# A change to a kernel

A Trainium2 kernel in Tile for eight cores. Each change is traced through the code before it is run; then its result is given, and at the end why.

## The inputs

From the reference program:

~~~python
kernel_name = 'mk_xattn_ffn_d1_seqx_r2_d04bd8'
~~~

The reference program's inputs, by name, type and shape, before any split over the cores:

~~~text
x: bfloat16 [4, 2048, 512]
ctx_768: bfloat16 [4, 77, 384]
L0_xattn_Wq: bfloat16 [512, 512]
L0_xattn_bq: bfloat16 [512]
L0_xattn_Wk: bfloat16 [384, 512]
L0_xattn_bk: bfloat16 [512]
L0_xattn_Wv: bfloat16 [384, 512]
L0_xattn_bv: bfloat16 [512]
L0_xattn_Wo: bfloat16 [512, 512]
L0_xattn_bo: bfloat16 [512]
L0_ffn_expert_embeddings: bfloat16 [8, 512]
L0_ffn_first_linear: bfloat16 [8, 1024, 512]
L0_ffn_second_linear: bfloat16 [8, 512, 1024]
~~~

## The kernel

This version passes the check below.

~~~python
import concourse.bass as bass
from concourse import mybir
from concourse.libnrt import CoreAddress, get_dma_mask_from_physical, logical_to_physical_core_id
BF = mybir.dt.bfloat16
F32 = mybir.dt.float32
I32 = mybir.dt.int32
A = mybir.AluOpType
AF = mybir.ActivationFunctionType
AX = mybir.AxisListType
G8 = [list(range(8))]
NT = 8
CAP = 160
Q = CAP // 16
SK = 77
BIG = 1.0e6
EPS = 1e-5
def input_shard_spec():
    return {}
def kernel(tc, ins, outs):
    nc = tc.nc
    V, S, P, T = nc.vector, nc.scalar, nc.gpsimd, nc.tensor
    x = ins["x"][:, :, :].rearrange("b s d -> (b s) d")
    out = outs[0][:, :, :].rearrange("b s d -> (b s) d")
    xv = x.rearrange("(c p r) d -> r p c d", p=128, r=8)
    ov = out.rearrange("(c p r) d -> c p r d", p=128, r=8)
    pid = nc.partition_id()
    sb = nc.dram_tensor("h_send", [8 * CAP, 512], BF, kind="Internal")
    yb = nc.dram_tensor("y_recv", [8 * CAP, 512], BF, kind="Internal")
    keep = tc.alloc_tile_pool(name="keep", bufs=1)
    attn = tc.alloc_tile_pool(name="attn", bufs=1)
    work = tc.alloc_tile_pool(name="work", bufs=2)
    xt = keep.tile([128, NT, 512], BF, name="xt")
    ctx = attn.tile([128, 3, 384], BF, name="ctx")
    ctxf = ins["ctx_768"][:, :, :].rearrange("b s d -> (b s) d")
    brow = attn.tile([16, 128], BF, name="brow")
    borow = attn.tile([1, 512], BF, name="borow")
    wk = attn.tile([128, 3, 512], BF, name="wk")
    wv = attn.tile([128, 3, 512], BF, name="wv")
    wq = attn.tile([128, 4, 512], BF, name="wq")
    wo = attn.tile([128, 4, 512], BF, name="wo")
    emb = attn.tile([8, 512], BF, name="emb")
    w1r = attn.tile([128, 8, 512], BF, name="w1r")
    w2r = attn.tile([128, 4, 1024], BF, name="w2r")
    for b in range(3):
        n = min(128, 308 - b * 128)
        nc.sync.dma_start(out=ctx[0:n, b, :], in_=ctxf[b * 128 : b * 128 + n, :])
    nc.sync.dma_start(out=wk[:], in_=ins["L0_xattn_Wk"][:, :].rearrange("(k p) d -> p k d", p=128))
    nc.sync.dma_start(out=xt[:, 0:2, :], in_=xv[bass.ds(pid, 1), :, 0:2, :].rearrange("o p c d -> (o p) c d"))
    nc.sync.dma_start(out=wq[:], in_=ins["L0_xattn_Wq"][:, :].rearrange("(k p) d -> p k d", p=128))
    for i, nm in enumerate(["bq", "bk", "bv", "bo"]):
        nc.scalar.dma_start(out=brow[4 * i : 4 * i + 4, :], in_=ins["L0_xattn_" + nm][:].rearrange("(g p) -> g p", p=128))
    nc.scalar.dma_start(out=borow[:], in_=ins["L0_xattn_bo"][:].rearrange("(o d) -> o d", o=1))
    nc.scalar.dma_start(out=emb[:], in_=ins["L0_ffn_expert_embeddings"][:, :])
    nc.sync.dma_start(out=wv[:], in_=ins["L0_xattn_Wv"][:, :].rearrange("(k p) d -> p k d", p=128))
    nc.sync.dma_start(out=wo[:], in_=ins["L0_xattn_Wo"][:, :].rearrange("(k p) d -> p k d", p=128))
    for b in range(1, 4):
        nc.sync.dma_start(
            out=xt[:, 2 * b : 2 * b + 2, :], in_=xv[bass.ds(pid, 1), :, 2 * b : 2 * b + 2, :].rearrange("o p c d -> (o p) c d")
        )
    nc.sync.dma_start(
        out=w1r[:], in_=ins["L0_ffn_first_linear"][bass.ds(pid, 1), :, :].rearrange("o (t p) h -> p (o t) h", p=128)
    )
    nc.sync.dma_start(
        out=w2r[:], in_=ins["L0_ffn_second_linear"][bass.ds(pid, 1), :, :].rearrange("o (t p) i -> p (o t) i", p=128)
    )
    ident = keep.tile([128, 128], BF, name="ident")
    V.memset(ident[:], 0.0)
    P.affine_select(out=ident[:], in_=ident[:], pattern=[[-1, 128]], compare_op=A.not_equal, fill=1.0, base=0, channel_multiplier=1)
    lst = keep.tile([128, 128], BF, name="lst")
    V.memset(lst[:], 1.0)
    P.affine_select(out=lst[:], in_=lst[:], pattern=[[1, 128]], compare_op=A.is_gt, fill=0.0, base=0, channel_multiplier=-1)
    ones = keep.tile([128, 128], BF, name="ones")
    V.memset(ones[:], 1.0)
    band = keep.tile([128, 16], F32, name="band")
    V.memset(band[:], 0.0)
    P.affine_select(out=band[:], in_=band[:], pattern=[[1, 16]], compare_op=A.not_equal, fill=1.0, base=-8, channel_multiplier=0)
    ohp = keep.tile([128, 8], F32, name="ohp")
    V.tensor_copy(out=ohp[:], in_=band[:, bass.ds(8 - pid, 8)])
    ecap_i = keep.tile([128, 8], I32, name="ecap_i")
    P.iota(ecap_i[:], pattern=[[CAP, 8]], base=0, channel_multiplier=0)
    ecap = keep.tile([128, 8], F32, name="ecap")
    V.tensor_copy(out=ecap[:], in_=ecap_i[:])
    ind = keep.tile([128, 3, 4], BF, name="ind")
    V.memset(ind[:], 1.0)
    P.affine_select(out=ind[:], in_=ind[:], pattern=[[128, 3], [-96, 4]], compare_op=A.is_ge, fill=0.0, base=0, channel_multiplier=1)
    P.affine_select(out=ind[:], in_=ind[:], pattern=[[-128, 3], [96, 4]], compare_op=A.is_ge, fill=0.0, base=SK - 1, channel_multiplier=-1)
    zt = keep.tile([128, Q, 512], BF, name="zt")
    P.memset(zt[:], 0.0)
    nc.scalar.dma_start(out=sb[:, :].rearrange("(p q) d -> p q d", p=128), in_=zt[:])
    yt = keep.tile([128, NT, 2, 512], BF, name="yt")
    P.memset(yt[:], 0.0)
    KB = attn.tile([128, 4, 4, 384], BF, name="KB")
    V.memset(KB[:], 0.0)
    VB = attn.tile([128, 4, 3, 4, 132], BF, name="VB")
    V.memset(VB[:], 0.0)
    psA = tc.alloc_tile_pool(name="psA", bufs=1, space=bass.MemoryType.PSUM)
    def pt():
        return psA.tile([128, 4, 128], BF, name="t", tag="t", bufs=1)
    def pm():
        return psA.tile([128, 512], F32, name="m", tag="m", bufs=2)
    def pr():
        return psA.tile([128, 2, 8], F32, name="r", tag="r", bufs=1)
    bcol = attn.tile([128, 16], F32, name="bcol")
    t = pt()
    T.transpose(t[:, 0, 0:16], brow[:], ident[0:16, 0:16])
    V.tensor_copy(out=bcol[:], in_=t[:, 0, 0:16])
    ET = attn.tile([128, 4, 8], BF, name="ET")
    t = pt()
    for k in range(4):
        T.transpose(t[:, k, 0:8], emb[:, k * 128 : (k + 1) * 128], ident[0:8, 0:8])
    V.tensor_copy(out=ET[:], in_=t[:, :, 0:8])
    ctxT = attn.tile([128, 3, 384], BF, name="ctxT")
    for b in range(3):
        n = min(128, 308 - b * 128)
        t = pt()
        for k in range(3):
            T.transpose(t[:, k, 0:n], ctx[0:n, b, k * 128 : (k + 1) * 128], ident[0:n, 0:n])
        S.copy(out=ctxT[:, :, b * 128 : b * 128 + n], in_=t[:, 0:3, 0:n])
    for g in range(4):
        m = pm()
        for k in range(3):
            T.matmul(m[:, 0:308], lhsT=wk[:, k, g * 128 : (g + 1) * 128], rhs=ctxT[:, k, 0:308], start=k == 0, stop=k == 2)
        for h in range(4):
            r = slice(32 * h, 32 * h + 32)
            V.tensor_scalar(
                out=KB[r, :, g, 96 * h : 96 * h + SK],
                in0=m[r, 0:308].rearrange("p (b s) -> p b s", b=4),
                scalar1=bcol[r, 4 + g : 5 + g],
                scalar2=None,
                op0=A.add,
            )
    for j in range(3):
        for b in range(4):
            V.tensor_copy(out=VB[:, b, j, :, 128:132], in_=ind[:, j : j + 1, :].to_broadcast([128, 4, 4]))
    VSEG = [(0, 0, 77, 0, 0), (1, 0, 32, 0, 96), (1, 32, 64, 1, 0), (1, 64, 77, 1, 32), (2, 0, 64, 1, 64), (2, 64, 77, 2, 0), (3, 0, 32, 2, 32), (3, 32, 64, 2, 64), (3, 64, 77, 2, 96)]
    def build_v(b):
        m = pm()
        for k in range(3):
            T.matmul(m[0:SK, :], lhsT=ctxT[:, k, b * SK : (b + 1) * SK], rhs=wv[:, k, :], start=k == 0, stop=k == 2)
        mv4 = m[:, :].rearrange("p (g h d) -> p g h d", g=4, h=4)
        for i, (h, k0, k1, j, p0) in enumerate(VSEG):
            o = VB[p0 : p0 + k1 - k0, b, j, :, 32 * h : 32 * h + 32]
            S.copy(out=o, in_=mv4[k0:k1, :, h, :])
    build_v(0)
    woT = attn.tile([128, 4, 512], BF, name="woT")
    for k in range(4):
        t = pt()
        for d in range(4):
            T.transpose(t[:, d, :], wo[:, k, d * 128 : (d + 1) * 128], ident[:])
        S.copy(out=woT[:, :, k * 128 : (k + 1) * 128], in_=t[:])
    woE = attn.tile([128, 2, 4, 8], BF, name="woE")
    m = pm()
    for k in range(4):
        for d in range(4):
            T.matmul(m[:, k * 8 : k * 8 + 8], lhsT=woT[:, d, k * 128 : (k + 1) * 128], rhs=ET[:, d, :], start=d == 0, stop=d == 3)
    mE = m[:, 0:32].rearrange("p (k e) -> p k e", k=4)
    V.tensor_copy(out=woE[:, 0], in_=mE)
    V.tensor_tensor(out=woE[:, 1], in0=mE, in1=woE[:, 0], op=A.subtract)
    bvb = attn.tile([128, 8, 128], BF, name="bvb")
    V.tensor_copy(out=bvb[:], in_=bcol[:, 8:16].unsqueeze(2).to_broadcast([128, 8, 128]))
    bob = attn.tile([128, 512], F32, name="bob")
    m = pm()
    for k in range(4):
        T.matmul(m[:], lhsT=bvb[:, k, :], rhs=wo[:, k, :], start=k == 0, stop=False)
    T.matmul(m[:], lhsT=ones[0:1, :], rhs=borow[:], start=False, stop=True)
    V.tensor_copy(out=bob[:], in_=m[:])
    ebs = attn.tile([128, 2, 8], F32, name="ebs")
    m = pm()
    for k in range(4):
        T.matmul(m[:, 0:8], lhsT=bvb[:, k, :], rhs=woE[:, 0, k, :], start=k == 0, stop=False)
        T.matmul(m[:, 0:8], lhsT=bvb[:, k, :], rhs=woE[:, 1, k, :], start=False, stop=False)
        T.matmul(m[:, 0:8], lhsT=bvb[:, 4 + k, :], rhs=ET[:, k, :], start=False, stop=k == 3)
    V.tensor_copy(out=ebs[:, 0, :], in_=m[:, 0:8])
    m = pm()
    for k in range(4):
        T.matmul(m[:, 0:8], lhsT=ones[:], rhs=ET[:, k, :], start=k == 0, stop=k == 3)
    V.tensor_scalar(out=ebs[:, 1, :], in0=m[:, 0:8], scalar1=-1.0, scalar2=None, op0=A.mult)
    mk = keep.tile([128, NT, 8], BF, name="mk")
    oh1 = keep.tile([128, NT, 8], F32, name="oh1")
    oh2 = keep.tile([128, NT, 8], F32, name="oh2")
    tb = keep.tile([128, NT, 8], F32, name="tb")
    wts = keep.tile([128, NT, 2], F32, name="wts")
    idxi = keep.tile([128, NT, 2], I32, name="idxi")
    x1 = keep.tile([128, NT, 512], F32, name="x1")
    cum = keep.tile([128, NT, 8], BF, name="cum")
    V.memset(cum[:, 0, :], 0.0)
    epst = keep.tile([128, 1], F32, name="epst")
    V.memset(epst[:], EPS)
    def rsqrt(o, m):
        ln = work.tile([128, 2], F32, name="ln", tag="ln")
        S.activation(out=ln[:], in_=m[:, :, 1], func=AF.Ln, bias=epst[:])
        S.activation(out=o[:], in_=ln[:], func=AF.Exp, scale=-0.5)
    def bc(ap, n=8):
        return ap.unsqueeze(2).to_broadcast([128, 2, n])
    def be(ap):
        return ap.unsqueeze(1).to_broadcast([128, 2, 8])
    for b in range(4):
        if b:
            build_v(b)
        cs = slice(2 * b, 2 * b + 2)
        xT = work.tile([128, 4, 256], BF, name="xT")
        xnT = work.tile([128, 4, 256], BF, name="xnT")
        st = work.tile([128, 2, 6], F32, name="st")
        mv = work.tile([128, 2, 2], F32, name="mv")
        rstd = work.tile([128, 2], F32, name="rstd")
        xn = work.tile([128, 2, 512], BF, name="xn")
        xb = work.tile([128, 2, 512], F32, name="xb")
        for i in range(2):
            c = 2 * b + i
            V.bn_stats(out=st[:, i, :], in_=xt[:, c, :])
            V.bn_aggr(out=mv[:, i, :], in_=st[:, i, :])
        rsqrt(rstd, mv)
        for i in range(2):
            c = 2 * b + i
            t = pt()
            for k in range(4):
                T.transpose(t[:, k, :], xt[:, c, k * 128 : (k + 1) * 128], ident[:])
            S.copy(out=xT[:, :, i * 128 : (i + 1) * 128], in_=t[:])
            V.tensor_scalar(out=xn[:, i, :], in0=xt[:, c, :], scalar1=mv[:, i, 0:1], scalar2=rstd[:, i : i + 1], op0=A.subtract, op1=A.mult)
            t = pt()
            for k in range(4):
                T.transpose(t[:, k, :], xn[:, i, k * 128 : (k + 1) * 128], ident[:])
            V.tensor_copy(out=xnT[:, :, i * 128 : (i + 1) * 128], in_=t[:])
            P.tensor_tensor(out=xb[:, i, :], in0=xt[:, c, :], in1=bob[:], op=A.add)
        qT = work.tile([128, 4, 256], BF, name="qT")
        for gp in range(2):
            m = pm()
            for gg in range(2):
                g = 2 * gp + gg
                for k in range(4):
                    T.matmul(m[:, gg * 256 : gg * 256 + 256], lhsT=wq[:, k, g * 128 : (g + 1) * 128], rhs=xnT[:, k, :], start=k == 0, stop=k == 3)
            for gg in range(2):
                g = 2 * gp + gg
                S.activation(out=qT[:, g, :], in_=m[:, gg * 256 : gg * 256 + 256], func=AF.Identity, bias=bcol[:, g : g + 1])
        PT = work.tile([128, 12, 256], BF, name="PT")
        for s2 in range(6):
            s = psA.tile([128, 2, 256], F32, name="s", tag="s", bufs=2)
            for u in range(2):
                g, j = divmod(2 * s2 + u, 3)
                T.matmul(s[:, u, :], lhsT=KB[:, b, g, j * 128 : (j + 1) * 128], rhs=qT[:, g, :], start=True, stop=True)
            S.activation(out=PT[:, 2 * s2 : 2 * s2 + 2, :], in_=s[:], func=AF.Exp, scale=32 ** -0.5)
        L = pr()
        st2 = work.tile([128, 2, 6], F32, name="st2")
        mv2 = work.tile([128, 2, 2], F32, name="mv2")
        rstd2 = work.tile([128, 2], F32, name="rstd2")
        for i in range(2):
            c = 2 * b + i
            o = psA.tile([128, 2, 512], F32, name="o", tag="o", bufs=1)
            for g in range(4):
                oo = o[:, g // 2, (g % 2) * 132 : (g % 2) * 132 + 132]
                for j in range(3):
                    T.matmul(oo, lhsT=PT[:, 3 * g + j, i * 128 : (i + 1) * 128], rhs=VB[:, b, j, g, :], start=j == 0, stop=j == 2)
            rs = work.tile([128, 4, 4], F32, name="rs")
            on = work.tile([128, 512], BF, name="on")
            for gp in range(2):
                ov4 = o[:, gp, 0:264].rearrange("p (g w) -> p g w", g=2)
                V.reciprocal(out=rs[:, 2 * gp : 2 * gp + 2, :], in_=ov4[:, :, 128:132])
                V.tensor_tensor(
                    out=on[:, gp * 256 : gp * 256 + 256].rearrange("p (g h d) -> p g h d", g=2, h=4),
                    in0=ov4[:, :, 0:128].rearrange("p g (h d) -> p g h d", h=4),
                    in1=rs[:, 2 * gp : 2 * gp + 2, :].unsqueeze(3).to_broadcast([128, 2, 4, 32]),
                    op=A.mult,
                )
            t = pt()
            for k in range(4):
                T.transpose(t[:, k, :], on[:, k * 128 : (k + 1) * 128], ident[:])
            oT = work.tile([128, 4, 128], BF, name="oT")
            S.copy(out=oT[:], in_=t[:])
            m = pm()
            for k in range(4):
                T.matmul(m[:], lhsT=oT[:, k, :], rhs=wo[:, k, :], start=k == 0, stop=k == 3)
            for k in range(4):
                T.matmul(L[:, i, :], lhsT=xT[:, k, i * 128 : (i + 1) * 128], rhs=ET[:, k, :], start=k == 0, stop=False)
                T.matmul(L[:, i, :], lhsT=oT[:, k, :], rhs=woE[:, 0, k, :], start=False, stop=False)
                T.matmul(L[:, i, :], lhsT=oT[:, k, :], rhs=woE[:, 1, k, :], start=False, stop=k == 3)
            V.tensor_tensor(out=x1[:, c, :], in0=m[:], in1=xb[:, i, :], op=A.add)
            V.bn_stats(out=st2[:, i, :], in_=x1[:, c, :])
            V.bn_aggr(out=mv2[:, i, :], in_=st2[:, i, :])
        rsqrt(rstd2, mv2)
        hh = work.tile([128, 2, 512], BF, name="hh")
        for i in range(2):
            c = 2 * b + i
            V.tensor_scalar(out=hh[:, i, :], in0=x1[:, c, :], scalar1=mv2[:, i, 0:1], scalar2=rstd2[:, i : i + 1], op0=A.subtract, op1=A.mult)
        d = work.tile([128, 2, 8], F32, name="d")
        d2 = work.tile([128, 2, 8], F32, name="d2")
        mx = work.tile([128, 2, 4], F32, name="mx")
        V.tensor_tensor(out=d[:], in0=L[:], in1=be(ebs[:, 0, :]), op=A.add)
        V.tensor_tensor(out=d2[:], in0=be(ebs[:, 1, :]), in1=bc(mv2[:, :, 0]), op=A.mult)
        V.tensor_tensor(out=d[:], in0=d[:], in1=d2[:], op=A.add)
        V.tensor_tensor(out=d[:], in0=d[:], in1=bc(rstd2[:]), op=A.mult)
        V.tensor_reduce(out=mx[:, :, 0], in_=d[:], axis=AX.X, op=A.max)
        V.tensor_tensor(out=oh1[:, cs, :], in0=d[:], in1=bc(mx[:, :, 0]), op=A.is_equal)
        V.scalar_tensor_tensor(out=d2[:], in0=oh1[:, cs, :], scalar=-1e30, in1=d[:], op0=A.mult, op1=A.add)
        V.tensor_reduce(out=mx[:, :, 1], in_=d2[:], axis=AX.X, op=A.max)
        V.tensor_tensor(out=oh2[:, cs, :], in0=d2[:], in1=bc(mx[:, :, 1]), op=A.is_equal)
        V.tensor_tensor(out=mx[:, :, 2], in0=mx[:, :, 1], in1=mx[:, :, 0], op=A.subtract)
        ex = work.tile([128, 2], F32, name="ex")
        S.activation(out=ex[:], in_=mx[:, :, 2], func=AF.Exp)
        V.tensor_scalar(out=mx[:, :, 3], in0=ex[:], scalar1=1.0, scalar2=None, op0=A.add)
        V.reciprocal(out=wts[:, cs, 0], in_=mx[:, :, 3])
        V.tensor_tensor(out=wts[:, cs, 1], in0=ex[:], in1=wts[:, cs, 0], op=A.mult)
        v2 = work.tile([128, 2], F32, name="v2")
        V.tensor_scalar(out=v2[:], in0=wts[:, cs, 1], scalar1=0.0, scalar2=None, op0=A.is_gt)
        V.tensor_tensor(out=oh2[:, cs, :], in0=oh2[:, cs, :], in1=bc(v2[:]), op=A.mult)
        V.tensor_tensor(out=mk[:, cs, :], in0=oh1[:, cs, :], in1=oh2[:, cs, :], op=A.add)
        for i in range(2):
            c = 2 * b + i
            if c + 1 < NT:
                V.tensor_tensor(out=cum[:, c + 1, :], in0=cum[:, c, :], in1=mk[:, c, :], op=A.add)
        pos = pr()
        for i in range(2):
            c = 2 * b + i
            T.matmul(pos[:, i, :], lhsT=lst[:], rhs=mk[:, c, :], start=True, stop=False)
            T.matmul(pos[:, i, :], lhsT=ones[:], rhs=cum[:, c, :], start=False, stop=True)
        V.tensor_scalar(out=d2[:], in0=pos[:], scalar1=float(CAP), scalar2=BIG, op0=A.is_ge, op1=A.mult)
        V.tensor_tensor(out=tb[:, cs, :], in0=pos[:], in1=be(ecap[:]), op=A.add)
        V.tensor_tensor(out=tb[:, cs, :], in0=tb[:, cs, :], in1=d2[:], op=A.add)
        idf = work.tile([128, 2, 2], F32, name="idf")
        V.tensor_tensor(out=d[:], in0=oh1[:, cs, :], in1=tb[:, cs, :], op=A.mult)
        V.tensor_reduce(out=idf[:, :, 0], in_=d[:], axis=AX.X, op=A.add)
        V.tensor_tensor(out=d[:], in0=oh2[:, cs, :], in1=tb[:, cs, :], op=A.mult)
        V.tensor_reduce(out=idf[:, :, 1], in_=d[:], axis=AX.X, op=A.add)
        V.tensor_scalar(out=v2[:], in0=v2[:], scalar1=-BIG, scalar2=BIG, op0=A.mult, op1=A.add)
        V.tensor_tensor(out=idf[:, :, 1], in0=idf[:, :, 1], in1=v2[:], op=A.add)
        V.tensor_copy(out=idxi[:, cs, :], in_=idf[:])
        for i in range(2):
            c = 2 * b + i
            for k in range(2):
                P.indirect_dma_start(
                    out=sb[:, :],
                    out_offset=bass.IndirectOffsetOnAxis(ap=idxi[:, c, k : k + 1], axis=0),
                    in_=hh[:, i, :],
                    in_offset=None,
                    bounds_check=8 * CAP - 1,
                    oob_is_err=False,
                )
    w1T = keep.tile([128, 4, 1024], BF, name="w1T")
    w2T = keep.tile([128, 8, 512], BF, name="w2T")
    for it in range(8):
        t = pt()
        for k in range(4):
            T.transpose(t[:, k, :], w1r[:, it, k * 128 : (k + 1) * 128], ident[:])
        (V.tensor_copy if it % 2 else S.copy)(out=w1T[:, :, it * 128 : (it + 1) * 128], in_=t[:])
    for ht in range(4):
        for ip in range(2):
            t = pt()
            for k in range(4):
                T.transpose(t[:, k, :], w2r[:, ht, (4 * ip + k) * 128 : (4 * ip + k + 1) * 128], ident[:])
            (V.tensor_copy if ip else S.copy)(out=w2T[:, 4 * ip : 4 * ip + 4, ht * 128 : (ht + 1) * 128], in_=t[:])
    mg = keep.tile([128, 8, 64], BF, name="mg")
    rvh = keep.tile([128, Q, 512], BF, name="rvh")
    with tc.collective(replica_groups=G8, shared_outs=[mg[:], rvh[:]], sems=2) as cc:
        inc = cc.remote_dma_broadcast_einops(
            mg[:], mk[:].rearrange("p c e -> p (c e)"), remote_sem=cc.sems[0], repeat="R p f -> S p R f"
        )
        inc2 = cc.remote_dma_broadcast_einops(
            rvh[:], sb[:, :], remote_sem=cc.sems[1], rearrange="R (S q a) d -> S (R a) q d", sizes={"S": 8, "q": Q, "a": 16}
        )
        cc.wait_inc(cc.sems[0], inc, acquire=[mg[:]])
        cc.wait_inc(cc.sems[1], inc2, acquire=[rvh[:]])
    psA.release()
    work.release()
    attn.release()
    ffn = tc.alloc_tile_pool(name="ffn", bufs=1)
    psB = tc.alloc_tile_pool(name="psB", bufs=1, space=bass.MemoryType.PSUM)
    hsT = ffn.tile([128, 4, Q * 128], BF, name="hsT")
    ysb = ffn.tile([128, Q, 512], BF, name="ysb")
    for q in range(Q):
        t = psB.tile([128, 4, 128], BF, name="t2", tag="t2", bufs=2)
        for k in range(4):
            T.transpose(t[:, k, :], rvh[:, q, k * 128 : (k + 1) * 128], ident[:])
        (V.tensor_copy if q % 2 else S.copy)(out=hsT[:, :, q * 128 : (q + 1) * 128], in_=t[:])
    for q0 in range(0, Q, 4):
        nq = min(4, Q - q0)
        it = ffn.tile([128, 8, 512], BF, name="it", tag="it", bufs=2)
        for mi in range(8):
            m = psB.tile([128, 512], F32, name="m1", tag="m1", bufs=3)
            for k in range(4):
                T.matmul(m[:, 0 : nq * 128], lhsT=w1T[:, k, mi * 128 : (mi + 1) * 128], rhs=hsT[:, k, q0 * 128 : (q0 + nq) * 128], start=k == 0, stop=k == 3)
            if mi % 2:
                V.tensor_scalar(out=it[:, mi, 0 : nq * 128], in0=m[:, 0 : nq * 128], scalar1=0.0, scalar2=None, op0=A.max)
            else:
                S.activation(out=it[:, mi, 0 : nq * 128], in_=m[:, 0 : nq * 128], func=AF.Relu)
        for q in range(q0, q0 + nq):
            m = psB.tile([128, 512], F32, name="m2", tag="m2", bufs=3)
            for mi in range(8):
                T.matmul(m[:], lhsT=it[:, mi, (q - q0) * 128 : (q - q0 + 1) * 128], rhs=w2T[:, mi, :], start=mi == 0, stop=mi == 7)
            (V.tensor_copy if q % 2 else S.copy)(out=ysb[:, q, :], in_=m[:])
    e_r = ffn.tile([128, 9, 64], F32, name="e_r")
    V.memset(e_r[:, 0, :], 0.0)
    for r in range(8):
        V.tensor_tensor(out=e_r[:, r + 1, :], in0=e_r[:, r, :], in1=mg[:, r, :], op=A.add)
    sbf = ffn.tile([128, 64], BF, name="sbf")
    V.tensor_copy(out=sbf[:], in_=e_r[:, 8, :])
    crun = ffn.tile([128, NT, 8], BF, name="crun")
    V.memset(crun[:, 0, :], 0.0)
    for c in range(NT - 1):
        V.tensor_tensor(out=crun[:, c + 1, :], in0=crun[:, c, :], in1=sbf[:, c * 8 : c * 8 + 8], op=A.add)
    gp_ = psB.tile([128, 512], F32, name="m2", tag="m2", bufs=3)
    T.matmul(gp_[:, 0:64], lhsT=lst[:], rhs=sbf[:], start=True, stop=False)
    T.matmul(gp_[:, 0:64], lhsT=ones[:], rhs=crun[:].rearrange("p c e -> p (c e)"), start=False, stop=True)
    V.tensor_tensor(out=e_r[:, 0:8, :], in0=e_r[:, 0:8, :], in1=gp_[:, 0:64].unsqueeze(1).to_broadcast([128, 8, 64]), op=A.add)
    kp = ffn.tile([128, 8, 64], BF, name="kp")
    V.scalar_tensor_tensor(out=kp[:], in0=e_r[:, 0:8, :], scalar=1024.0, in1=mg[:], op0=A.is_lt, op1=A.mult)
    kt = psB.tile([128, 512], F32, name="m2", tag="m2", bufs=3)
    T.matmul(kt[:], lhsT=ones[:], rhs=kp[:].rearrange("p r f -> p (r f)"), start=True, stop=True)
    kre = ffn.tile([128, 8, 8], F32, name="kre")
    V.tensor_reduce(out=kre[:], in_=kt[:].rearrange("p (r c e) -> p r e c", r=8, c=8), axis=AX.X, op=A.add)
    ksel = ffn.tile([128, 8, 8], F32, name="ksel")
    lim = ffn.tile([128, 8], F32, name="lim")
    V.tensor_tensor(out=ksel[:], in0=kre[:], in1=ohp[:].unsqueeze(2).to_broadcast([128, 8, 8]), op=A.mult)
    V.tensor_reduce(out=lim[:], in_=ksel[:].rearrange("p r e -> p e r"), axis=AX.X, op=A.add)
    V.tensor_tensor(out=lim[:], in0=lim[:], in1=ecap[:], op=A.add)
    cmp = ffn.tile([128, NT, 8], F32, name="cmp")
    kw = ffn.tile([128, NT, 2], F32, name="kw")
    cm2 = ffn.tile([128, NT, 8], F32, name="cm2")
    V.tensor_tensor(out=cmp[:], in0=tb[:], in1=lim[:].unsqueeze(1).to_broadcast([128, NT, 8]), op=A.is_lt)
    V.tensor_tensor(out=cm2[:], in0=cmp[:], in1=oh1[:], op=A.mult)
    V.tensor_reduce(out=kw[:, :, 0], in_=cm2[:], axis=AX.X, op=A.add)
    V.tensor_tensor(out=cm2[:], in0=cmp[:], in1=oh2[:], op=A.mult)
    V.tensor_reduce(out=kw[:, :, 1], in_=cm2[:], axis=AX.X, op=A.add)
    V.tensor_tensor(out=kw[:], in0=kw[:], in1=wts[:], op=A.mult)
    with tc.collective(replica_groups=G8, shared_outs=[yb[:, :]], sems=1) as cc:
        inc = cc.remote_dma_broadcast_einops(
            yb[:, :], ysb[:], remote_sem=cc.sems[0], rearrange="R (S a) q d -> S (R q a) d", sizes={"S": 8, "q": Q, "a": 16}
        )
        cc.wait_inc(cc.sems[0], inc, acquire=[yb[:, :]])
    z = ffn.tile([128, NT, 512], BF, name="z")
    ob = ffn.tile([128, NT, 7, 512], BF, name="ob")
    for c in range(NT):
        for k in range(2):
            P.indirect_dma_start(
                out=yt[:, c, k, :],
                out_offset=None,
                in_=yb[:, :],
                in_offset=bass.IndirectOffsetOnAxis(ap=idxi[:, c, k : k + 1], axis=0),
                bounds_check=8 * CAP - 1,
                oob_is_err=False,
            )
        f = ffn.tile([128, 512], F32, name="f", tag="f", bufs=2)
        V.scalar_tensor_tensor(out=f[:], in0=yt[:, c, 0, :], scalar=kw[:, c, 0:1], in1=x1[:, c, :], op0=A.mult, op1=A.add)
        V.scalar_tensor_tensor(out=z[:, c, :], in0=yt[:, c, 1, :], scalar=kw[:, c, 1:2], in1=f[:], op0=A.mult, op1=A.add)
    with tc.collective(replica_groups=G8, shared_outs=[ob[:]], sems=8) as cc:
        for arm in tc.SwitchCoreId([mybir.EngineType.Pool]):
            r = arm.logical % 8
            base = arm.logical - r
            tgt = logical_to_physical_core_id(base, arm.node_id_4)
            tp = CoreAddress.from_physical(tgt)
            if r:
                mask = get_dma_mask_from_physical(arm.pa.phys, tgt)
                for c in range(NT):
                    cc.remote_dma(ob[:, c, r - 1, :], z[:, c, :], remote_sem=cc.sems[c], pid=tp.pnc, routing_id=tp.rid, dma_engine_mask=mask)
            else:
                cc.wait_entry_barrier(synchronizes=[])
                n = sum(
                    bin(get_dma_mask_from_physical(logical_to_physical_core_id(base + s, arm.node_id_4), tgt)).count("1")
                    for s in range(1, 8)
                )
                for c in range(NT):
                    cc.wait_inc(cc.sems[c], n, acquire=[ob[:, c]])
    for c in range(NT):
        nc.scalar.dma_start(out=ov[c][:, 0, :], in_=z[:, c, :], cond=(pid == 0))
        nc.sync.dma_start(out=ov[c][:, 1:8, :], in_=ob[:, c], cond=(pid == 0))
    psB.release()
    ffn.release()
    keep.release()
~~~

## The check

Each version is built for the chip and then run in the instruction-level simulator with its race detector on. The run must end, and the outputs must be finite and agree with the reference within bounds. A version can fail by a data race, a semaphore race, a deadlock, NaN or inf, wrong values, a read of memory that it has not written, or a refusal by the build. The simulator fills memory that was never written with NaN and refuses most reads of bytes that still belong to an earlier tile. Tile gives a tile its slot at its first write; tiles of one tag take their slots in the order in which the code first writes them, while other ready work may be reordered; a deadlock over slots is found when the kernel is built. The race detector takes semaphore waits and drains, with what follows from them, as order. Queue order serves between TensorE's matmuls and transposes, except in the row-tile case below; on another engine it does not order a compute instruction's write after an earlier compute instruction's read, whatever the distance. It also counts as data races, when nothing orders them, two engines on one PSUM bank and 32-partition quadrant, reads included; two matmuls from different row tiles of one tiling mode into one bank and quadrant; and two Pool instructions in which different Q7 cores both read or both write the same 16 partitions, the cores being counted from each operand's start partition. A wait on an engine's compute instruction covers its earlier compute instructions. Most reads of SBUF or PSUM bytes last written under another tensor's name are refused, padding included.

## Change 1, to the kernel above

~~~diff
--- before.py
+++ after.py
@@ -29,6 +29,7 @@
     keep = tc.alloc_tile_pool(name="keep", bufs=1)
     attn = tc.alloc_tile_pool(name="attn", bufs=1)
     work = tc.alloc_tile_pool(name="work", bufs=2)
+    S.preload_act_table_set("natural_log_exp_and_others")
     xt = keep.tile([128, NT, 512], BF, name="xt")
     ctx = attn.tile([128, 3, 384], BF, name="ctx")
     ctxf = ins["ctx_768"][:, :, :].rearrange("b s d -> (b s) d")
@@ -95,11 +96,10 @@
     V.memset(VB[:], 0.0)
     psA = tc.alloc_tile_pool(name="psA", bufs=1, space=bass.MemoryType.PSUM)
     def pt():
-        return psA.tile([128, 4, 128], BF, name="t", tag="t", bufs=1)
+        return psA.tile([128, 4, 128], BF, name="t", tag="t", bufs=4)
     def pm():
-        return psA.tile([128, 512], F32, name="m", tag="m", bufs=2)
-    def pr():
-        return psA.tile([128, 2, 8], F32, name="r", tag="r", bufs=1)
+        return psA.tile([128, 512], F32, name="m", tag="m", bufs=3)
+    rl = psA.tile([128, 2, NT, 8], F32, name="rl")
     bcol = attn.tile([128, 16], F32, name="bcol")
     t = pt()
     T.transpose(t[:, 0, 0:16], brow[:], ident[0:16, 0:16])
@@ -137,10 +137,12 @@
         m = pm()
         for k in range(3):
             T.matmul(m[0:SK, :], lhsT=ctxT[:, k, b * SK : (b + 1) * SK], rhs=wv[:, k, :], start=k == 0, stop=k == 2)
-        mv4 = m[:, :].rearrange("p (g h d) -> p g h d", g=4, h=4)
+        vs = work.tile([SK, 512], BF, name="vs", tag="vs")
+        S.copy(out=vs[:], in_=m[0:SK, :])
+        mv4 = vs[:].rearrange("p (g h d) -> p g h d", g=4, h=4)
         for i, (h, k0, k1, j, p0) in enumerate(VSEG):
             o = VB[p0 : p0 + k1 - k0, b, j, :, 32 * h : 32 * h + 32]
-            S.copy(out=o, in_=mv4[k0:k1, :, h, :])
+            P.tensor_copy(out=o, in_=mv4[k0:k1, :, h, :])
     build_v(0)
     woT = attn.tile([128, 4, 512], BF, name="woT")
     for k in range(4):
@@ -234,30 +236,29 @@
                 S.activation(out=qT[:, g, :], in_=m[:, gg * 256 : gg * 256 + 256], func=AF.Identity, bias=bcol[:, g : g + 1])
         PT = work.tile([128, 12, 256], BF, name="PT")
         for s2 in range(6):
-            s = psA.tile([128, 2, 256], F32, name="s", tag="s", bufs=2)
+            s = pm()[:].rearrange("p (u f) -> p u f", u=2)
             for u in range(2):
                 g, j = divmod(2 * s2 + u, 3)
                 T.matmul(s[:, u, :], lhsT=KB[:, b, g, j * 128 : (j + 1) * 128], rhs=qT[:, g, :], start=True, stop=True)
-            S.activation(out=PT[:, 2 * s2 : 2 * s2 + 2, :], in_=s[:], func=AF.Exp, scale=32 ** -0.5)
-        L = pr()
+            S.activation(out=PT[:, 2 * s2 : 2 * s2 + 2, :], in_=s, func=AF.Exp, scale=32 ** -0.5)
+        L = rl[:, 0, cs, :]
         st2 = work.tile([128, 2, 6], F32, name="st2")
         mv2 = work.tile([128, 2, 2], F32, name="mv2")
         rstd2 = work.tile([128, 2], F32, name="rstd2")
         for i in range(2):
             c = 2 * b + i
-            o = psA.tile([128, 2, 512], F32, name="o", tag="o", bufs=1)
-            for g in range(4):
-                oo = o[:, g // 2, (g % 2) * 132 : (g % 2) * 132 + 132]
-                for j in range(3):
-                    T.matmul(oo, lhsT=PT[:, 3 * g + j, i * 128 : (i + 1) * 128], rhs=VB[:, b, j, g, :], start=j == 0, stop=j == 2)
             rs = work.tile([128, 4, 4], F32, name="rs")
             on = work.tile([128, 512], BF, name="on")
             for gp in range(2):
-                ov4 = o[:, gp, 0:264].rearrange("p (g w) -> p g w", g=2)
-                V.reciprocal(out=rs[:, 2 * gp : 2 * gp + 2, :], in_=ov4[:, :, 128:132])
+                o = psA.tile([128, 2, 132], F32, name="o", tag="o", bufs=2)
+                for gg in range(2):
+                    g = 2 * gp + gg
+                    for j in range(3):
+                        T.matmul(o[:, gg, :], lhsT=PT[:, 3 * g + j, i * 128 : (i + 1) * 128], rhs=VB[:, b, j, g, :], start=j == 0, stop=j == 2)
+                V.reciprocal(out=rs[:, 2 * gp : 2 * gp + 2, :], in_=o[:, :, 128:132])
                 V.tensor_tensor(
                     out=on[:, gp * 256 : gp * 256 + 256].rearrange("p (g h d) -> p g h d", g=2, h=4),
-                    in0=ov4[:, :, 0:128].rearrange("p g (h d) -> p g h d", h=4),
+                    in0=o[:, :, 0:128].rearrange("p g (h d) -> p g h d", h=4),
                     in1=rs[:, 2 * gp : 2 * gp + 2, :].unsqueeze(3).to_broadcast([128, 2, 4, 32]),
                     op=A.mult,
                 )
@@ -284,7 +285,7 @@
         d = work.tile([128, 2, 8], F32, name="d")
         d2 = work.tile([128, 2, 8], F32, name="d2")
         mx = work.tile([128, 2, 4], F32, name="mx")
-        V.tensor_tensor(out=d[:], in0=L[:], in1=be(ebs[:, 0, :]), op=A.add)
+        V.tensor_tensor(out=d[:], in0=L, in1=be(ebs[:, 0, :]), op=A.add)
         V.tensor_tensor(out=d2[:], in0=be(ebs[:, 1, :]), in1=bc(mv2[:, :, 0]), op=A.mult)
         V.tensor_tensor(out=d[:], in0=d[:], in1=d2[:], op=A.add)
         V.tensor_tensor(out=d[:], in0=d[:], in1=bc(rstd2[:]), op=A.mult)
@@ -307,13 +308,13 @@
             c = 2 * b + i
             if c + 1 < NT:
                 V.tensor_tensor(out=cum[:, c + 1, :], in0=cum[:, c, :], in1=mk[:, c, :], op=A.add)
-        pos = pr()
+        pos = rl[:, 1, cs, :]
         for i in range(2):
             c = 2 * b + i
             T.matmul(pos[:, i, :], lhsT=lst[:], rhs=mk[:, c, :], start=True, stop=False)
             T.matmul(pos[:, i, :], lhsT=ones[:], rhs=cum[:, c, :], start=False, stop=True)
-        V.tensor_scalar(out=d2[:], in0=pos[:], scalar1=float(CAP), scalar2=BIG, op0=A.is_ge, op1=A.mult)
-        V.tensor_tensor(out=tb[:, cs, :], in0=pos[:], in1=be(ecap[:]), op=A.add)
+        V.tensor_scalar(out=d2[:], in0=pos, scalar1=float(CAP), scalar2=BIG, op0=A.is_ge, op1=A.mult)
+        V.tensor_tensor(out=tb[:, cs, :], in0=pos, in1=be(ecap[:]), op=A.add)
         V.tensor_tensor(out=tb[:, cs, :], in0=tb[:, cs, :], in1=d2[:], op=A.add)
         idf = work.tile([128, 2, 2], F32, name="idf")
         V.tensor_tensor(out=d[:], in0=oh1[:, cs, :], in1=tb[:, cs, :], op=A.mult)
@@ -427,40 +428,38 @@
         cc.wait_inc(cc.sems[0], inc, acquire=[yb[:, :]])
     z = ffn.tile([128, NT, 512], BF, name="z")
     ob = ffn.tile([128, NT, 7, 512], BF, name="ob")
-    for c in range(NT):
-        for k in range(2):
-            P.indirect_dma_start(
-                out=yt[:, c, k, :],
-                out_offset=None,
-                in_=yb[:, :],
-                in_offset=bass.IndirectOffsetOnAxis(ap=idxi[:, c, k : k + 1], axis=0),
-                bounds_check=8 * CAP - 1,
-                oob_is_err=False,
-            )
-        f = ffn.tile([128, 512], F32, name="f", tag="f", bufs=2)
-        V.scalar_tensor_tensor(out=f[:], in0=yt[:, c, 0, :], scalar=kw[:, c, 0:1], in1=x1[:, c, :], op0=A.mult, op1=A.add)
-        V.scalar_tensor_tensor(out=z[:, c, :], in0=yt[:, c, 1, :], scalar=kw[:, c, 1:2], in1=f[:], op0=A.mult, op1=A.add)
     with tc.collective(replica_groups=G8, shared_outs=[ob[:]], sems=8) as cc:
-        for arm in tc.SwitchCoreId([mybir.EngineType.Pool]):
-            r = arm.logical % 8
-            base = arm.logical - r
-            tgt = logical_to_physical_core_id(base, arm.node_id_4)
-            tp = CoreAddress.from_physical(tgt)
-            if r:
-                mask = get_dma_mask_from_physical(arm.pa.phys, tgt)
-                for c in range(NT):
+        for c in range(NT):
+            for k in range(2):
+                P.indirect_dma_start(
+                    out=yt[:, c, k, :],
+                    out_offset=None,
+                    in_=yb[:, :],
+                    in_offset=bass.IndirectOffsetOnAxis(ap=idxi[:, c, k : k + 1], axis=0),
+                    bounds_check=8 * CAP - 1,
+                    oob_is_err=False,
+                )
+            f = ffn.tile([128, 512], F32, name="f", tag="f", bufs=2)
+            V.scalar_tensor_tensor(out=f[:], in0=yt[:, c, 0, :], scalar=kw[:, c, 0:1], in1=x1[:, c, :], op0=A.mult, op1=A.add)
+            V.scalar_tensor_tensor(out=z[:, c, :], in0=yt[:, c, 1, :], scalar=kw[:, c, 1:2], in1=f[:], op0=A.mult, op1=A.add)
+            for arm in tc.SwitchCoreId([mybir.EngineType.Pool]):
+                r = arm.logical % 8
+                base = arm.logical - r
+                tgt = logical_to_physical_core_id(base, arm.node_id_4)
+                tp = CoreAddress.from_physical(tgt)
+                if r:
+                    mask = get_dma_mask_from_physical(arm.pa.phys, tgt)
                     cc.remote_dma(ob[:, c, r - 1, :], z[:, c, :], remote_sem=cc.sems[c], pid=tp.pnc, routing_id=tp.rid, dma_engine_mask=mask)
-            else:
-                cc.wait_entry_barrier(synchronizes=[])
-                n = sum(
-                    bin(get_dma_mask_from_physical(logical_to_physical_core_id(base + s, arm.node_id_4), tgt)).count("1")
-                    for s in range(1, 8)
-                )
-                for c in range(NT):
+                else:
+                    if c == 0:
+                        cc.wait_entry_barrier(synchronizes=[])
+                    n = sum(
+                        bin(get_dma_mask_from_physical(logical_to_physical_core_id(base + s, arm.node_id_4), tgt)).count("1")
+                        for s in range(1, 8)
+                    )
                     cc.wait_inc(cc.sems[c], n, acquire=[ob[:, c]])
-    for c in range(NT):
-        nc.scalar.dma_start(out=ov[c][:, 0, :], in_=z[:, c, :], cond=(pid == 0))
-        nc.sync.dma_start(out=ov[c][:, 1:8, :], in_=ob[:, c], cond=(pid == 0))
+            nc.scalar.dma_start(out=ov[c][:, 0, :], in_=z[:, c, :], cond=(pid == 0))
+            nc.sync.dma_start(out=ov[c][:, 1:8, :], in_=ob[:, c], cond=(pid == 0))
     psB.release()
     ffn.release()
     keep.release()
~~~

### Trace

1. Hunks in order.
 - `S.preload_act_table_set(...)` is added on the Activation queue; it names no buffer.
 - `pt()` goes from `bufs=1` to `bufs=4`, and `pm()` from `bufs=2` to `bufs=3`. `pr()` is replaced by one tile `rl` of [128, 2, 8, 8] F32 in psA.
 - `build_v` now evacuates PSUM to a new SBUF tile `vs` (tag "vs", work pool, bufs 2), and Pool copies `vs` into VB.
 - Tag "s" is removed and the scores go through `pm()`. `L` becomes `rl[:, 0, cs, :]`.
 - Tag "o" goes from one [128, 2, 512] tile to two slots of [128, 2, 132]. `pos` becomes `rl[:, 1, cs, :]`.
 - The uses of `L` and `pos` drop their `[:]`.
 - The tail joins three loops over c into one inside the collective: gathers, combine, switch arm and output DMAs for each c.

2. PSUM space, the first thing the pool hunk changes. Does psA still fit in eight banks? A PSUM partition holds 16 KiB as 8 banks of 2 KiB, which is what the Trainium skill's PSUM page gives. A PSUM tile is padded to one bank, and two live tiles never share a bank.
 Before the change:
 - "t": 4 × 128 × 2 = 1024 bytes, 1 bank, 1 slot: 1.
 - "m": 512 × 4 = 2048 bytes, 2 slots: 2.
 - "r": 64 bytes, padded to a bank, 1 slot: 1.
 - "s": 2 × 256 × 4 = 2048 bytes, 2 slots: 2.
 - "o": 2 × 512 × 4 = 4096 bytes, 1 slot: 2.
 The sum is 8, an exact fit.
 After the change:
 - "t": 1024 bytes, padded to 2048, 4 slots: 4.
 - "m": 3 slots: 3.
 - "rl": 2 × 8 × 8 × 4 = 512 bytes, padded to a bank: 1.
 - "o": 2 × 132 × 4 = 1056 bytes, padded to a bank, 2 slots: 2.
 The sum is 10 banks, or 20480 bytes against 16384.

3. Could the count be wrong because the padding is smaller than a bank? Unpadded, the bytes would be 4096 + 6144 + 512 + 2112 = 12864, which fits. With 1 KiB tiles packed two to a bank, "t" would take two banks and the sum would be 8. The passing pools can be set against this. psB holds t2 (1024 bytes, 2 slots), m1 (3) and m2 (3), which is 2 + 3 + 3 = 8 under bank padding. psA before is likewise 8 under bank padding, with a 1 KiB tag held to `bufs=1`. Both are consistent with padding to a bank without proving it alone; the stated padding rule decides for 10.

4. Does any release make room? `psA.release()` comes after the first collective, while all four tags belong to the one pool opened by `psA = tc.alloc_tile_pool(name="psA", bufs=1, space=bass.MemoryType.PSUM)`. Slots belong to tags, so "o" does not borrow from "t". "t", "m" and "o" are all live in the same trip: the `pt()` tiles for xT and on, the `pm()` tiles for qT and the scores, and `o`. `rl` lives from the first L matmul at b=0 to the last `pos` read at b=3. Nothing brings ten back to eight.

5. `build_v` next. `S.copy(out=vs[:], in_=m[0:SK, :])` writes partitions 0 to 76 of `vs`, and the segments read at most k1 = 77, so each byte read is written. Pool reads SBUF here and not PSUM, which is legal. Destinations such as (1, 0, 32, 0, 96) start at 96 and end at 128. `vs` is 1024 bytes with two slots; b=2 takes the first slot again once the copies for b=0 have finished.

6. Do the Pool copies meet the Q7 clause? Segment (0, 0, 77, 0, 0) has core 2 reading partitions 32 to 47 of `vs`, counted from start 0. Segment (1, 32, 64, 1, 0) starts at 32, so core 0 reads those same partitions. On the write side, (0, 0, 77, 0, 0) writes partitions 32 to 47 by core 2, and (1, 64, 77, 1, 32) writes from 32 by core 0. The Trainium skill's GPSIMD page says consecutive Pool instructions are no barrier between cores. The columns and bytes differ between segments, so an ordinary data dependency does not follow. Whether the builder puts a wait there is not shown by the printed lines. This remains open as a possible data race, but it is met only in a run.

7. Scores in "m". `s = pm()[:].rearrange("p (u f) -> p u f", u=2)` gives [128, 2, 256] F32, the same 2 KiB. Each u is a single matmul with `start=True, stop=True`, so the second clearing the bank's bits loses nothing from the first. With three slots, s2 = 0, 1, 2 take fresh slots as they come free, and s2 = 3 waits for the Exp of s2 = 0. That is no cycle.

8. `o` per gp. Two groups of 132 columns share a bank. The group for gg=0 is finished (j=2) before gg=1 starts, so the bit clearing costs nothing. 264 F32 columns are below 512. The readers `o[:, :, 128:132]` and `o[:, :, 0:128]` cover what was written.

9. `rl`. L for b=0 uses columns [0, 0:2] and `pos` uses [1, 0:2], all in one bank. For each i the L group closes before the next starts; `pos` does likewise. A `start=True` between L steps of another block would drop partial sums, but all are writes to one tensor in one bank, which Tile tracks per bank, with TensorE in queue order. VectorE reads of that bank are serialised against the matmuls by the same tracker. The values hold.

10. The tail. For c=0 the gathers feed f and z, then the arm sends `z[:, c, :]` or waits on `cc.sems[c]`. Core 0 waits on sems[0] before its gathers for c=1, while the senders need no signal from core 0 beyond entry, and `if c == 0` keeps the entry barrier before any wait. For c=7 it is sems[7], the eighth of `sems=8`. Each c has its own semaphore with count n, so increments for different c do not mix. Output DMAs inside the collective read `ob[:, c]` after its acquire; the printed lines do not show whether the builder accepts them there.

11. Weighing: ten padded banks against eight is certain on every schedule and met when the pool is laid out, before any simulation. The Pool core overlap of step 6 is only possible, and later. The forecast is a refusal for lack of PSUM space; the remaining doubt is whether 1 KiB tiles might share a bank after all.

Verdict before the run: the build refuses it (chance of passing: 14 in 100).

### Result

The version was refused by the build.

~~~text
ValueError: Not enough space for pool "psA" with 20 kb per partition, max_allocated=0 in MemoryType.PSUM. There was 8 banks left
Pool allocated at kernel.py:110
~~~

## Trying a fix

Step 2 found it: the message's 20 kb per partition for pool "psA" is its ten padded banks, "t" 4, "m" 3, `rl` 1 and "o" 2, against the 8 banks left. Two must go; "t" at `bufs=2` yields them and keeps every other new buffer.

~~~diff
--- before.py
+++ after.py
@@ -97,5 +97,5 @@
     psA = tc.alloc_tile_pool(name="psA", bufs=1, space=bass.MemoryType.PSUM)
     def pt():
-        return psA.tile([128, 4, 128], BF, name="t", tag="t", bufs=4)
+        return psA.tile([128, 4, 128], BF, name="t", tag="t", bufs=2)
     def pm():
         return psA.tile([128, 512], F32, name="m", tag="m", bufs=3)
~~~

The pool now asks for 2 + 3 + 1 + 2 = 8 banks, an exact fit, and "t" still has one slot more than before the change. Each transpose group is copied out before its slot is needed again, so no slot cycle follows. The larger risk is what the refusal hid: the Pool copies of step 6 let different Q7 cores use the same 16 partitions, and the merged tail is untried. That leaves the run about even. Chance of passing: 50 in 100.

The patched version passed the check.

The patched version passed the check; it was not run on a chip. The run confirms that the pool with "t" at `bufs=2` is accepted, and shows no fault in the Pool copies or the merged tail. The patch cures the shortage and gives up two of the three added "t" slots. Holding "m" at two slots and "t" at three would also sum to eight; no run tried that.

## Why change 1 failed

The rule that decides is that every PSUM tile is padded to a whole bank: the Trainium skill gives eight 2 KiB banks per partition, and the padding is the language's rule. Unpadded, the tiles would fit. Before the change the pool stood exactly at the limit, protected by its single "t" slot and two "m" slots. Removing "s" freed two banks, but the added "t" and "m" slots cost four.

On a chip. The build refuses this version, so no program exists and nothing reaches a chip.

The trace in hindsight. The forecast was right. Step 2 decided it, and the refusal settles the padding doubt of step 3.

Step 10 is false where it says "Core 0 waits on sems[0] before its gathers for c=1". By default `cc.wait_inc` executes nothing and holds no engine; core 0's later accesses to `ob[:, c]` wait for the count.

Step 6 left a possible Pool race open, and step 10 a doubt about output DMAs inside the collective. The patched version keeps both, and it passed: the check reports no race in the copies and the builder accepts the DMAs there. What orders the copies is not shown by the printed lines.

To carry over. When a change alters `bufs` or tile shapes in a PSUM pool, round the largest tile of each tag up to whole 2 KiB banks, multiply by the tag's slots, and compare the sum over all tags with the eight banks, less those that other open PSUM pools hold.
